# A change to a kernel

A Trainium2 kernel in Tile for eight cores. Each change is traced through the code before it is run; then its result is given, and at the end why.

## The inputs

From the reference program:

~~~python
kernel_name = 'mk_adj_preln_d1_adj_r2_b2a7dd'
_drawn_inputs = setup_float32
def setup_float32(seed: int=0):
    np.random.seed(seed)
    _w = jnp.asarray
    def _rec_inputs():
        import jax
        import jax.numpy as jnp
        _gk = jax.random.key(0)
        x = 7.22e-05 + 1 * jax.random.normal(jax.random.fold_in(_gk, 1), (4096, 512), jnp.float32)
        _a = jax.random.bernoulli(jax.random.fold_in(_gk, 2), 0.00195312, (4096, 4096))
        _a = jnp.logical_or(_a, jnp.swapaxes(_a, -1, -2))
        _a = jnp.logical_or(_a, jnp.eye(4096, dtype=bool))
        _af = _a.astype(jnp.float32)
        adj = _af
        return (x, adj)
    x, adj = _rec_inputs()
    def _L0_gnn_setup():
        import jax, jax.numpy as jnp
        import numpy as np
        N = 4096
        D = 512
        key = jax.random.key(0)
        ks = jax.random.split(key, 13)
        w_scale = 1.0 / np.sqrt(D)
        inp = {'query': jax.random.normal(ks[0], (N, D), dtype=jnp.float32), 'key': jax.random.normal(ks[1], (N, D), dtype=jnp.float32), 'value': jax.random.normal(ks[2], (N, D), dtype=jnp.float32), 'adj_matrix': jax.random.randint(ks[3], (N, N), 0, 2).astype(jnp.float32), 'Wq': jax.random.normal(ks[4], (D, D), dtype=jnp.float32) * w_scale, 'bq': jax.random.normal(ks[5], (D,), dtype=jnp.float32) * 0.01, 'Wk': jax.random.normal(ks[6], (D, D), dtype=jnp.float32) * w_scale, 'bk': jax.random.normal(ks[7], (D,), dtype=jnp.float32) * 0.01, 'Wv': jax.random.normal(ks[8], (D, D), dtype=jnp.float32) * w_scale, 'bv': jax.random.normal(ks[9], (D,), dtype=jnp.float32) * 0.01, 'Wm': jax.random.normal(ks[10], (D, D), dtype=jnp.float32) * w_scale, 'bm': jax.random.normal(ks[11], (D,), dtype=jnp.float32) * 0.01}
        return inp
    _L0_gnn_all = _L0_gnn_setup()
    _L0_gnn_in = {k: v for k, v in _L0_gnn_all.items() if k in ('key', 'value', 'Wq', 'bq', 'Wk', 'bk', 'Wv', 'bv', 'Wm', 'bm')}
    del _L0_gnn_all
    return {'x': x, 'adj': adj, 'L0_gnn_key': _L0_gnn_in['key'], 'L0_gnn_value': _L0_gnn_in['value'], 'L0_gnn_Wq': _L0_gnn_in['Wq'], 'L0_gnn_bq': _L0_gnn_in['bq'], 'L0_gnn_Wk': _L0_gnn_in['Wk'], 'L0_gnn_bk': _L0_gnn_in['bk'], 'L0_gnn_Wv': _L0_gnn_in['Wv'], 'L0_gnn_bv': _L0_gnn_in['bv'], 'L0_gnn_Wm': _L0_gnn_in['Wm'], 'L0_gnn_bm': _L0_gnn_in['bm']}
def setup_float32(seed=0):
    import zlib
    import numpy as np
    out = dict(_drawn_inputs(seed))
    spreads = {}
    factors = {'L0_gnn_bq': 64.0, 'L0_gnn_bk': 64.0, 'L0_gnn_bv': 6.089, 'L0_gnn_bm': 5.69}
    for name, (base, spread) in spreads.items():
        noise = np.random.default_rng([zlib.crc32(name.encode()), seed]).standard_normal(out[name].shape)
        drawn = base * np.exp(spread * noise) if base else spread * noise
        out[name] = jnp.asarray(drawn.astype(out[name].dtype))
    for name, factor in factors.items():
        out[name] = (out[name] * factor).astype(out[name].dtype)
    return out
def setup_inputs():
    return {k: jnp.asarray(v).astype(jnp.bfloat16) for k, v in setup_float32(0).items()}
~~~

## The kernel

This version passes the check below.

~~~python
from contextlib import ExitStack
import concourse.bass as bass
from concourse import mybir
from concourse.libnrt import PhysicalAddress, get_dma_mask_from_physical, logical_to_physical_core_id
from concourse.bass_isa import ReduceOp
from concourse.masks import make_identity
BF = mybir.dt.bfloat16
F32 = mybir.dt.float32
ACT = mybir.ActivationFunctionType
ALU = mybir.AluOpType
AX = mybir.AxisListType
N, D, P, R = 4096, 512, 128, 8
ROWS = N // R
NT = ROWS // P
DC = D // P
MC = N // P
OC = D // R
MW = 1024
NEG = -1e9
SCALE = 1.0 / 64.0 / NEG
THR = 1e-5 / 1e9
EPS = 1e-5
def input_shard_spec():
    rows = ("core_a", "core_b", "hbm")
    return {"x": (rows, None), "adj": (rows, None), "L0_gnn_Wm": (rows, None), "L0_gnn_bm": (rows,)}
def kernel(tc, ins, outs):
    nc = tc.nc
    x, adj = ins["x"], ins["adj"]
    key, value = ins["L0_gnn_key"], ins["L0_gnn_value"]
    Wq, Wk, Wv, Wm = (ins["L0_gnn_W" + c] for c in "qkvm")
    bq, bk, bv, bm = (ins["L0_gnn_b" + c] for c in "qkvm")
    out = outs[0]
    groups = [list(range(R))]
    with (
        tc.sbuf_pool(name="const", bufs=1) as cp,
        tc.sbuf_pool(name="small", bufs=2) as sp,
        tc.sbuf_pool(name="hp", bufs=4) as hp,
        tc.psum_pool(name="ps_s", bufs=2) as ps_s,
        tc.psum_pool(name="ps_u", bufs=2) as ps_u,
        ExitStack() as stage,
    ):
        ps_m = stage.enter_context(tc.psum_pool(name="ps_m", bufs=2))
        xs = cp.tile([P, NT, D], BF, name="xs")
        wqk = cp.tile([P, 2, DC, D], BF, name="wqk")
        wq, wk = wqk[:, 0], wqk[:, 1]
        wv = cp.tile([P, DC, D], BF, name="wv")
        wmT = cp.tile([P, DC, OC], BF, name="wmT")
        keyT = cp.tile([P, DC, N], BF, name="keyT")
        adjs = cp.tile([P, NT, N], BF, name="adjs")
        vals = cp.tile([P, MC, D], BF, name="vals")
        bcol = cp.tile([P, 3, DC], BF, name="bcol")
        bm_row = cp.tile([1, OC], BF, name="bm_row")
        tbs = [cp.tile([P, N], F32, name=f"tb{t}") for t in range(NT)]
        order = tc.manual_schedule(
            engines={
                mybir.EngineType.PE, mybir.EngineType.DVE, mybir.EngineType.Activation, mybir.EngineType.SP
            }
        )
        order.__enter__()
        warm = cp.tile([P, D], BF, name="warm")
        nc.vector.memset(warm[:], 0.0)
        brow = cp.tile([3 * DC, P], BF, name="brow")
        def load_x(t, n=1):
            nc.sync.dma_start(
                out=xs[:, t : t + n, :], in_=x[t * P : (t + n) * P, :].rearrange("(t p) d -> p t d", p=P)
            )
        def load_w(w, W, c, n):
            nc.sync.dma_start(out=w[:, c : c + n, :], in_=W[c * P : (c + n) * P, :].rearrange("(c p) d -> p c d", p=P))
        load_w(wq, Wq, 0, 1)
        load_w(wk, Wk, 0, 1)
        load_x(0)
        load_w(wk, Wk, 1, 1)
        load_w(wq, Wq, 1, 1)
        load_w(wq, Wq, 2, 2)
        load_w(wk, Wk, 2, 2)
        load_x(1)
        for i, b in enumerate((bq, bk, bv)):
            nc.gpsimd.dma_start(out=brow[i * DC : (i + 1) * DC, :], in_=b.rearrange("(c p) -> c p", p=P))
        adj_r = adj.rearrange("(t p) m -> p t m", p=P)
        def transpose_key(g):
            cols = slice(g * 512, (g + 1) * 512)
            nc.sync.dma_start_transpose(out=keyT[:, :, cols], in_=key[cols, :])
        def load_adj01(g):
            cols = slice(g * 512, (g + 1) * 512)
            nc.sync.dma_start(out=adjs[:, 0:2, cols], in_=adj_r[:, 0:2, cols])
        load_x(2, 2)
        for g in range(2):
            transpose_key(g)
            load_adj01(g)
        def load_adj(t, half, eng=nc.sync):
            cols = slice(half * 2048, half * 2048 + 2048)
            eng.dma_start(out=adjs[:, t, cols], in_=adj_r[:, t, cols])
        val_r = value.rearrange("(c p) d -> p c d", p=P)
        def load_value(g):
            nc.sync.dma_start(out=vals[:, g * 2 : g * 2 + 4, :], in_=val_r[:, g * 2 : g * 2 + 4, :])
        ident = cp.tile([P, P], BF, name="ident")
        make_identity(nc, ident[:])
        nc.gpsimd.dma_start(out=bm_row[:], in_=bm[None, :])
        ones = cp.tile([1, P], BF, name="ones")
        nc.gpsimd.memset(ones[:], 1.0)
        epst = cp.tile([P, 1], F32, name="epst")
        nc.vector.memset(epst[:], EPS)
        hT = cp.tile([P, DC, 2 * P], BF, name="hT")
        mv = cp.tile([P, NT, 2], F32, name="mv")
        rstd = cp.tile([P, NT], F32, name="rstd")
        nmr = cp.tile([P, NT], F32, name="nmr")
        sts = [None] * NT
        def stats_part(t, g, n, of):
            if g == 0:
                sts[t] = hp.tile([P, of, 6], F32, name="st")
            for i in range(g, g + n):
                nc.vector.bn_stats(out=sts[t][:, i, :], in_=xs[:, t, i * D // of : (i + 1) * D // of])
        def deviation(t):
            nc.vector.bn_aggr(out=mv[:, t, :], in_=sts[t][:])
            if t >= 2:
                tt = slice(t, t + 1)
                nc.gpsimd.tensor_scalar(out=nmr[:, tt], in0=mv[:, t, 0:1], scalar1=-1.0, scalar2=None, op0=ALU.mult)
        def root(t):
            tt = slice(t, t + 1)
            nc.scalar.activation(out=rstd[:, tt], in_=mv[:, t, 1:2], func=ACT.Sqrt, bias=epst[:], scale=1.0)
        hs = [None] * 2
        h23 = cp.tile([P, 2, D], BF, name="h23")
        hT23 = cp.tile([P, 2, DC, P], BF, name="hT23")
        def invert(t):
            tt = slice(t, t + 1)
            nc.vector.reciprocal(out=rstd[:, tt], in_=rstd[:, tt])
        def normalize(t):
            tt = slice(t, t + 1)
            if t >= 2:
                nc.gpsimd.tensor_tensor(out=nmr[:, tt], in0=nmr[:, tt], in1=rstd[:, tt], op=ALU.mult)
                nc.scalar.activation(
                    out=h23[:, t - 2, :], in_=xs[:, t, :], func=ACT.Relu, bias=nmr[:, tt], scale=rstd[:, tt]
                )
                return
            hs[t] = hp.tile([P, D], BF, name="h")
            nc.vector.tensor_scalar(
                out=hs[t][:], in0=xs[:, t, :], scalar1=mv[:, t, 0:1], scalar2=rstd[:, tt],
                op0=ALU.subtract, op1=ALU.mult,
            )
        def transpose_h(t):
            pt = ps_s.tile([P, DC, P], BF, name="pt", tag="ps")
            for c in range(DC):
                nc.tensor.transpose(pt[:, c, :], hs[t][:, c * P : (c + 1) * P], ident[:])
            tt = slice(t * P, (t + 1) * P)
            if t == 0:
                nc.scalar.activation(out=hT[:, :, tt], in_=pt[:], func=ACT.Relu)
            else:
                nc.vector.tensor_scalar(out=hT[:, :, tt], in0=pt[:], scalar1=0.0, scalar2=None, op0=ALU.max)
        pw = ps_s.tile([P, D], F32, name="pw", tag="ps")
        def keep_warm(n, w=D):
            for _ in range(n):
                nc.tensor.matmul(pw[:, 0:w], warm[:, 0:P], warm[:, 0:w], start=True, stop=True)
        m1 = cp.tile([P, DC, D], BF, name="m1")
        bcols = cp.tile([P, 2 * DC], F32, name="bcols")
        w1 = cp.tile([P, DC], BF, name="w1")
        bqk = cp.tile([P, DC], F32, name="bqk")
        bqk_sum = cp.tile([P, 1], F32, name="bqk_sum")
        qT = cp.tile([P, DC, ROWS], BF, name="qT")
        crow = cp.tile([P, NT], F32, name="crow")
        pm = [None] * DC
        def m1_part(f, cs):
            if cs[0] == 0:
                pm[f] = (ps_u if f < 2 else ps_m).tile([P, D], F32, name="pm", tag="pu" if f < 2 else "m")
            for c in cs:
                nc.tensor.matmul(
                    pm[f][:], wq[:, c, f * P : (f + 1) * P], wk[:, c, :], start=c == 0, stop=c == DC - 1
                )
        def m1_evac(f):
            (nc.vector.tensor_copy if f == 1 else nc.scalar.copy)(out=m1[:, f, :], in_=pm[f][:])
        def bias_columns():
            pb = ps_s.tile([P, 2 * DC], F32, name="pb", tag="ps")
            for w, b, k in ((wk, 0, 0), (wq, 1, DC)):
                for i in range(DC):
                    for c in range(DC):
                        nc.tensor.matmul(
                            pb[:, k + i : k + i + 1], w[:, c, i * P : (i + 1) * P], bcol[:, b, c : c + 1],
                            start=c == 0, stop=c == DC - 1,
                        )
            nc.vector.tensor_scalar(out=bcols[:], in0=pb[:], scalar1=SCALE, scalar2=None, op0=ALU.mult)
            nc.vector.tensor_copy(out=w1[:], in_=pb[:, DC : 2 * DC])
        def project_q(t):
            tt = slice(t * P, (t + 1) * P)
            pq = (ps_u if t < 2 else ps_m).tile([P, DC, P], F32, name="pq", tag="pu" if t < 2 else "m")
            for i in range(DC):
                for c in range(DC):
                    nc.tensor.matmul(
                        pq[:, i, :], m1[:, c, i * P : (i + 1) * P], hT[:, c, tt] if t < 2 else hT23[:, t - 2, c, :],
                        start=c == 0, stop=c == DC - 1,
                    )
            nd = DC if t < 2 else 2
            nc.vector.scalar_tensor_tensor(
                out=qT[:, 0:nd, tt], in0=pq[:, 0:nd, :], scalar=SCALE,
                in1=bcols[:, 0:nd].unsqueeze(2).to_broadcast([P, nd, P]), op0=ALU.mult, op1=ALU.add,
            )
            for i in range(nd, DC):
                nc.scalar.activation(
                    out=qT[:, i, tt], in_=pq[:, i, :], func=ACT.Identity, bias=bcols[:, i : i + 1], scale=SCALE
                )
        def row_const(t):
            tt = slice(t * P, (t + 1) * P)
            pc = (ps_m if t < 2 else ps_u).tile([P, 1], F32, name="pc", tag="m" if t < 2 else "pu")
            for c in range(DC):
                nc.tensor.matmul(
                    pc[:], hT[:, c, tt] if t < 2 else hT23[:, t - 2, c, :], w1[:, c : c + 1],
                    start=c == 0, stop=c == DC - 1,
                )
            nc.vector.tensor_scalar(
                out=crow[:, t : t + 1], in0=pc[:], scalar1=SCALE, scalar2=bqk_sum[:],
                op0=ALU.mult, op1=ALU.add,
            )
        keep_warm(5)
        keep_warm(1, 128)
        stats_part(0, 0, 1, 1)
        deviation(0)
        root(0)
        invert(0)
        normalize(0)
        for f in range(DC):
            m1_part(f, (0,))
        m1_part(0, (1,))
        pbt = ps_s.tile([P, 3 * DC], BF, name="pbt", tag="ps")
        nc.tensor.transpose(pbt[:], brow[:], ident[0 : 3 * DC, 0 : 3 * DC])
        nc.vector.tensor_copy(out=bcol[:].rearrange("p a b -> p (a b)"), in_=pbt[:])
        nc.gpsimd.tensor_tensor(out=bqk[:], in0=bcol[:, 0, :], in1=bcol[:, 1, :], op=ALU.mult)
        nc.gpsimd.tensor_tensor(out=bqk[:, 0:2], in0=bqk[:, 0:2], in1=bqk[:, 2:4], op=ALU.add)
        nc.gpsimd.tensor_tensor(out=bqk[:, 0:1], in0=bqk[:, 0:1], in1=bqk[:, 1:2], op=ALU.add)
        nc.gpsimd.partition_all_reduce(bqk_sum[:], bqk[:, 0:1], P, ReduceOp.add)
        nc.gpsimd.tensor_scalar(out=bqk_sum[:], in0=bqk_sum[:], scalar1=SCALE, scalar2=None, op0=ALU.mult)
        for f in range(1, DC):
            m1_part(f, (1,))
        transpose_h(0)
        stats_part(1, 0, 1, 1)
        deviation(1)
        m1_part(0, (2, 3))
        m1_evac(0)
        root(1)
        m1_part(1, (2, 3))
        m1_evac(1)
        invert(1)
        normalize(1)
        m1_part(2, (2, 3))
        m1_evac(2)
        m1_part(3, (2, 3))
        m1_evac(3)
        stats_part(2, 0, 1, 1)
        deviation(2)
        bias_columns()
        transpose_h(1)
        root(2)
        invert(2)
        normalize(2)
        stats_part(3, 0, 1, 1)
        deviation(3)
        root(3)
        project_q(0)
        invert(3)
        normalize(3)
        project_q(1)
        row_const(0)
        row_const(1)
        bvb = cp.tile([P, DC, P], BF, name="bvb")
        nc.gpsimd.tensor_copy(out=bvb[:], in_=bcol[:, 2, :].unsqueeze(2).to_broadcast([P, DC, P]))
        sm = cp.tile([P, NT, 2], F32, name="sm")
        rs = cp.tile([P, NT], F32, name="rs")
        mx = cp.tile([P, NT, 4], F32, name="mx")
        def magnitude(t, g):
            cols = slice(g * MW, (g + 1) * MW)
            nc.scalar.activation(out=adjs[:, t, cols], in_=tbs[t][:, cols], func=ACT.Abs)
        def scores(t, m0, w=MW, pool=ps_s, mag=True):
            if w < MW and m0 % MW == 0:
                head[t] = ps_s.tile([P, MW], F32, name="ps", tag="ps")
            off = m0 % MW
            ps = head[t][:, off : off + w] if w < MW else pool.tile([P, w], F32, name="ps", tag="ps")
            for s in range(0, w, 512):
                for c in range(DC):
                    nc.tensor.matmul(
                        ps[:, s : s + 512], qT[:, c, t * P : (t + 1) * P], keyT[:, c, m0 + s : m0 + s + 512],
                        start=c == 0, stop=c == DC - 1,
                    )
            cols = slice(m0, m0 + w)
            nc.vector.scalar_tensor_tensor(
                out=tbs[t][:, cols], in0=ps[:], scalar=crow[:, t : t + 1], in1=adjs[:, t, cols],
                op0=ALU.add, op1=ALU.mult,
            )
            if w == MW and mag:
                magnitude(t, m0 // MW)
        def flag(t, g):
            f = adjs[:, t, g * MW : (g + 1) * MW]
            nc.vector.tensor_scalar(out=f, in0=f, scalar1=THR, scalar2=None, op0=ALU.is_lt)
        def fill(t, g):
            cols = slice(g * MW, (g + 1) * MW)
            tb = tbs[t][:, cols]
            nc.vector.tensor_tensor_reduce(
                out=tb, in0=adjs[:, t, cols], in1=tb, op0=ALU.add, op1=ALU.max,
                scale=NEG, scalar=-3e38, accum_out=mx[:, t, g : g + 1],
            )
        pT = [tb[:].bitcast(BF)[:, 0:N].rearrange("p (c n) -> p c n", n=P) for tb in tbs]
        nms = [None] * NT
        def row_max(t):
            nms[t] = sp.tile([P, 1], F32, name="nm")
            nc.vector.tensor_reduce(out=nms[t][:], in_=mx[:, t, :], axis=AX.X, op=ALU.max, negate=True)
        def softmax_half(t, k):
            if k == 0 and nms[t] is None:
                row_max(t)
            cols = slice(k * (N // 2), (k + 1) * (N // 2))
            nc.scalar.activation(
                out=adjs[:, t, cols], in_=tbs[t][:, cols], func=ACT.Exp, bias=nms[t][:], scale=1.0,
                accum_out=sm[:, t, k : k + 1],
            )
            nc.sync.dma_start_transpose(
                out=pT[t][:, k * (MC // 2) : (k + 1) * (MC // 2), :], in_=adjs[:, t, cols]
            )
        def softmax(t):
            softmax_half(t, 0)
            softmax_half(t, 1)
        def row_scale(t):
            tt = slice(t, t + 1)
            nc.vector.tensor_tensor(out=rs[:, tt], in0=sm[:, t, 0:1], in1=sm[:, t, 1:2], op=ALU.add)
            nc.vector.reciprocal(out=rs[:, tt], in_=rs[:, tt])
        m2 = wqk[:].rearrange("p a c d -> p (a c d)")[:, 0 : R * (DC + 1) * OC].rearrange(
            "p (r c f) -> p r c f", r=R, f=OC
        )
        m2_mine = cp.tile([P, DC + 1, OC], BF, name="m2_mine")
        def combine_out():
            p2 = ps_u.tile([P, DC + 1, OC], F32, name="p2", tag="pu")
            for i in range(DC + 1):
                for c in range(DC):
                    lhsT = wv[:, c, i * P : (i + 1) * P] if i < DC else bvb[:, c, :]
                    nc.tensor.matmul(
                        p2[:, i, :], lhsT, wmT[:, c, :], start=c == 0, stop=i < DC and c == DC - 1
                    )
            nc.tensor.matmul(p2[:, DC, :], ones[:], bm_row[:], start=False, stop=True)
            nc.scalar.copy(out=m2_mine[:], in_=p2[:])
            with tc.collective(replica_groups=groups, shared_outs=[m2], sems=1) as cc:
                inc = cc.remote_dma_broadcast_einops(
                    m2.rearrange("p r c f -> p r (c f)"), m2_mine[:].rearrange("p c f -> p (c f)"),
                    remote_sem=cc.sems[0], repeat="R p f -> S p R f",
                )
                cc.wait_inc(cc.sems[0], inc, acquire=[m2])
        head = [None] * 2
        scores(0, 0, 512)
        transpose_key(2)
        load_adj01(2)
        nc.sync.dma_start_transpose(
            out=hT23[:].rearrange("p t c n -> p (t c) n"), in_=h23[:].rearrange("p t d -> p (t d)")
        )
        for g in range(3, 6):
            transpose_key(g)
            load_adj01(g)
        transpose_key(6)
        nc.sync.dma_start(out=adjs[:, 2, 0:MW], in_=adj_r[:, 2, 0:MW])
        transpose_key(7)
        load_adj01(6)
        load_adj01(7)
        nc.sync.dma_start_transpose(out=wmT[:], in_=Wm[:, :])
        nc.sync.dma_start(out=wv[:], in_=Wv.rearrange("(c p) d -> p c d", p=P))
        nc.sync.dma_start(out=adjs[:, 2, MW : 2 * MW], in_=adj_r[:, 2, MW : 2 * MW])
        load_value(0)
        load_value(2)
        scores(1, 0, 512)
        nc.scalar.activation(out=warm[:, 0:1], in_=epst[:], func=ACT.Exp)
        scores(0, 512, 512)
        scores(1, 512, 512)
        magnitude(0, 0)
        magnitude(1, 0)
        scores(0, 1024, 512)
        scores(1, 1024, 512)
        flag(0, 0)
        project_q(2)
        row_const(2)
        flag(1, 0)
        fill(0, 0)
        project_q(3)
        row_const(3)
        scores(0, 1536, 512)
        magnitude(0, 1)
        scores(1, 1536, 512)
        magnitude(1, 1)
        fill(1, 0)
        flag(0, 1)
        fill(0, 1)
        stage.close()
        ps_x = stage.enter_context(tc.psum_pool(name="ps_x", bufs=1))
        scores(0, 2048)
        flag(1, 1)
        scores(1, 2048, pool=ps_x, mag=False)
        magnitude(1, 2)
        flag(0, 2)
        fill(0, 2)
        scores(2, 0, mag=False)
        scores(0, 3072)
        scores(1, 3072, pool=ps_x, mag=False)
        flag(0, 3)
        fill(0, 3)
        row_max(0)
        fill(1, 1)
        combine_out()
        load_adj(2, 1, nc.scalar)
        softmax_half(0, 0)
        load_value(4)
        magnitude(1, 3)
        load_adj(3, 0, nc.scalar)
        flag(1, 2)
        softmax_half(0, 1)
        load_value(6)
        load_adj(3, 1)
        xb = tbs[0][:, N // 2 :].rearrange("p (t d) -> p t d", d=D)
        def out_bias(t):
            nc.vector.tensor_tensor(
                out=xb[:, t, :].rearrange("p (r f) -> p r f", f=OC),
                in0=xs[:, t, :].rearrange("p (r f) -> p r f", f=OC), in1=m2[:, :, DC, :], op=ALU.add,
            )
        pus = [None] * NT
        def pv(t, g, n=4):
            if g == 0:
                pus[t] = ps_u.tile([P, D], F32, name="pu", tag="pu")
            for c in range(g * 2, (g + n) * 2):
                nc.tensor.matmul(pus[t][:], pT[t][:, c, :], vals[:, c, :], start=c == 0, stop=c == MC - 1)
        us, uTs = [None] * NT, [None] * NT
        def u_evac(t):
            us[t] = sp.tile([P, D], BF, name="u")
            nc.scalar.activation(out=us[t][:], in_=pus[t][:], func=ACT.Copy, scale=rs[:, t : t + 1])
        def u_transpose(t):
            uTs[t] = sp.tile([P, DC, P], BF, name="uT")
            nc.sync.dma_start_transpose(out=uTs[t][:], in_=us[t][:])
        dst = out.rearrange("(r t p) f -> t p r f", r=R, t=NT)
        o = wv
        def project_out(t):
            po = ps_m.tile([P, D], F32, name="po", tag="m")
            for c in range(DC):
                nc.tensor.matmul(po[:], uTs[t][:, c, :], m2[:, :, c, :], start=c == 0, stop=c == DC - 1)
            if t == 0:
                nc.vector.tensor_tensor(out=o[:, t, :], in0=po[:], in1=xb[:, t, :], op=ALU.add)
            else:
                finish(t, po, slice(0, D))
        puT = {}
        def pvT(t, d, parts=(0, 1)):
            if 0 in parts:
                pool, tag = (ps_m, "m") if (t, d) in ((1, 1), (1, 2)) else (ps_u, "pu")
                puT[t, d] = pool.tile([P, P], F32, name="put", tag=tag)
            pu = puT[t, d]
            for c in range(parts[0] * MC // 2, (parts[-1] + 1) * MC // 2):
                nc.tensor.matmul(
                    pu[:], vals[:, c, d * P : (d + 1) * P], pT[t][:, c, :], start=c == 0, stop=c == MC - 1
                )
            if 1 not in parts:
                return
            if d == 0:
                uTs[t] = sp.tile([P, DC, P], BF, name="uT")
            copy = nc.vector.tensor_copy if (t == 1 and d > 0) or (t == NT - 1 and d == DC - 1) else nc.scalar.copy
            copy(out=uTs[t][:, d, :], in_=pu[:])
        def finish(t, po, cols):
            nc.vector.scalar_tensor_tensor(
                out=o[:, t, cols], in0=po[:], scalar=rs[:, t : t + 1], in1=xb[:, t, cols],
                op0=ALU.mult, op1=ALU.add,
            )
        H = D // 2
        pos = [None] * 2
        def project_last(c, k):
            if c == 0:
                pos[k] = ps_s.tile([P, H], F32, name="poh", tag="ps")
            nc.tensor.matmul(
                pos[k][:], uTs[3][:, c, :], m2[:, k * R // 2 : (k + 1) * R // 2, c, :],
                start=c == 0, stop=c == DC - 1,
            )
            if c == DC - 1:
                finish(3, pos[k], slice(k * H, (k + 1) * H))
        load_value(8)
        magnitude(2, 0)
        scores(2, 1024)
        fill(1, 2)
        scores(2, 2048)
        flag(1, 3)
        fill(1, 3)
        softmax_half(1, 0)
        load_value(10)
        load_value(12)
        load_value(14)
        softmax_half(1, 1)
        row_scale(0)
        scores(2, 3072, pool=ps_x)
        stage.close()
        ps_m = stage.enter_context(tc.psum_pool(name="ps_n", bufs=2))
        scores(3, 0)
        flag(2, 0)
        fill(2, 0)
        flag(2, 1)
        fill(2, 1)
        scores(3, 1024)
        flag(2, 2)
        fill(2, 2)
        pv(0, 0)
        flag(2, 3)
        fill(2, 3)
        softmax(2)
        scores(3, 2048)
        pv(0, 4)
        flag(3, 0)
        fill(3, 0)
        scores(3, 3072)
        flag(3, 1)
        fill(3, 1)
        pv(0, 8, 2)
        pvT(1, 0, (0,))
        pvT(1, 1, (0,))
        pv(0, 10, 2)
        pvT(1, 2, (0,))
        pv(0, 12)
        flag(3, 2)
        fill(3, 2)
        flag(3, 3)
        fill(3, 3)
        u_evac(0)
        u_transpose(0)
        pvT(1, 0, (1,))
        softmax(3)
        pvT(1, 1, (1,))
        row_scale(1)
        for t in range(NT):
            out_bias(t)
        pvT(1, 2, (1,))
        pvT(1, 3)
        project_out(0)
        row_scale(2)
        pvT(2, 0)
        project_out(1)
        pvT(2, 1)
        pvT(2, 2)
        pvT(2, 3)
        row_scale(3)
        pvT(3, 0)
        project_out(2)
        pvT(3, 1)
        pvT(3, 2)
        pvT(3, 3)
        for c, k in ((0, 0), (1, 0), (2, 0), (0, 1), (3, 0), (1, 1), (2, 1), (3, 1)):
            project_last(c, k)
        order.__exit__(None, None, None)
        every = keyT[:].rearrange("p t (r f) -> p t r f", r=R)
        halves = [slice(k * H, (k + 1) * H) for k in range(2)]
        pieces = [((0, 1), range(1, R), halves), ((2,), range(1, R), halves)]
        pieces += [((3,), senders, [w]) for w in halves for senders in (range(1, 3), range(3, 5), range(5, R))]
        with tc.collective(replica_groups=groups, shared_outs=[keyT[:]], sems=len(pieces)) as cc:
            for arm in tc.SwitchCoreId([mybir.EngineType.Pool, mybir.EngineType.SP], n=256):
                rank = arm.logical % R
                ranks = [
                    logical_to_physical_core_id(arm.logical - rank + r, arm.node_id_4 & 1, trn_type="TRN2")
                    for r in range(R)
                ]
                root = PhysicalAddress.from_phys(ranks[0])
                if rank == 0:
                    cc.wait_entry_barrier(synchronizes=[])
                    for i, (sem, (ts, senders, cols)) in enumerate(zip(cc.sems, pieces)):
                        if i in (0, 2):
                            own = slice(0, 2) if i == 0 else slice(2, 4)
                            nc.sync.dma_start(out=dst[own, :, 0, :].rearrange("t p f -> p t f"), in_=o[:, own, :])
                        total = sum(get_dma_mask_from_physical(ranks[r], ranks[0]).bit_count() for r in senders)
                        total *= len(ts)
                        span = slice(senders[0], senders[-1] + 1)
                        wide = slice(cols[0].start, cols[-1].stop)
                        cc.wait_inc(sem, total, acquire=[every[:, ts[0] : ts[-1] + 1, span, wide]])
                        for t in ts:
                            for w in cols:
                                nc.sync.dma_start(out=dst[t][:, span, w], in_=every[:, t, span, w])
                    continue
                for sem, (ts, senders, cols) in zip(cc.sems, pieces):
                    for t in ts if rank in senders else ():
                        wide = slice(cols[0].start, cols[-1].stop)
                        cc.remote_dma(
                            every[:, t, rank, wide], o[:, t, wide], remote_sem=sem, pid=root.pnc,
                            routing_id=root.rid, dma_engine_mask=get_dma_mask_from_physical(ranks[rank], ranks[0]),
                        )
~~~

## The check

Each version is built for the chip and then run in the instruction-level simulator with its race detector on. The run must end, and the outputs must be finite and agree with the reference within bounds. A version can fail by a data race, a semaphore race, a deadlock, NaN or inf, wrong values, a read of memory that it has not written, or a refusal by the build. The simulator fills memory that was never written with NaN and refuses most reads of bytes that still belong to an earlier tile. Tile gives a tile its slot at its first write; tiles of one tag take their slots in the order in which the code first writes them, while other ready work may be reordered; a deadlock over slots is found when the kernel is built.

## Change 1, to the kernel above

~~~diff
--- before.py
+++ after.py
@@ -2,7 +2,6 @@
 import concourse.bass as bass
 from concourse import mybir
 from concourse.libnrt import PhysicalAddress, get_dma_mask_from_physical, logical_to_physical_core_id
-from concourse.bass_isa import ReduceOp
 from concourse.masks import make_identity
 BF = mybir.dt.bfloat16
 F32 = mybir.dt.float32
@@ -152,9 +151,9 @@
                 nc.tensor.matmul(pw[:, 0:w], warm[:, 0:P], warm[:, 0:w], start=True, stop=True)
         m1 = cp.tile([P, DC, D], BF, name="m1")
         bcols = cp.tile([P, 2 * DC], F32, name="bcols")
-        w1 = cp.tile([P, DC], BF, name="w1")
         bqk = cp.tile([P, DC], F32, name="bqk")
-        bqk_sum = cp.tile([P, 1], F32, name="bqk_sum")
+        one_col = cp.tile([P, 1], BF, name="one_col")
+        nc.gpsimd.memset(one_col[:], 1.0)
         qT = cp.tile([P, DC, ROWS], BF, name="qT")
         crow = cp.tile([P, NT], F32, name="crow")
         pm = [None] * DC
@@ -177,7 +176,6 @@
                             start=c == 0, stop=c == DC - 1,
                         )
             nc.vector.tensor_scalar(out=bcols[:], in0=pb[:], scalar1=SCALE, scalar2=None, op0=ALU.mult)
-            nc.vector.tensor_copy(out=w1[:], in_=pb[:, DC : 2 * DC])
         def project_q(t):
             tt = slice(t * P, (t + 1) * P)
             pq = (ps_u if t < 2 else ps_m).tile([P, DC, P], F32, name="pq", tag="pu" if t < 2 else "m")
@@ -196,18 +194,25 @@
                 nc.scalar.activation(
                     out=qT[:, i, tt], in_=pq[:, i, :], func=ACT.Identity, bias=bcols[:, i : i + 1], scale=SCALE
                 )
+        gs = [None] * NT
+        def weighted_sum(t):
+            acc = hp.tile([P, P], F32, name="acc")
+            gs[t] = hp.tile([P, P], BF, name="gs")
+            for c in range(DC):
+                h = hT[:, c, t * P : (t + 1) * P] if t < 2 else hT23[:, t - 2, c, :]
+                w = bcols[:, DC + c : DC + c + 1]
+                if c == 0:
+                    nc.gpsimd.tensor_scalar(
+                        out=acc[:], in0=h, scalar1=w, scalar2=bqk[:, 0:1], op0=ALU.mult, op1=ALU.add
+                    )
+                else:
+                    nc.gpsimd.scalar_tensor_tensor(
+                        out=acc[:] if c < DC - 1 else gs[t][:], in0=h, scalar=w, in1=acc[:], op0=ALU.mult, op1=ALU.add
+                    )
         def row_const(t):
-            tt = slice(t * P, (t + 1) * P)
             pc = (ps_m if t < 2 else ps_u).tile([P, 1], F32, name="pc", tag="m" if t < 2 else "pu")
-            for c in range(DC):
-                nc.tensor.matmul(
-                    pc[:], hT[:, c, tt] if t < 2 else hT23[:, t - 2, c, :], w1[:, c : c + 1],
-                    start=c == 0, stop=c == DC - 1,
-                )
-            nc.vector.tensor_scalar(
-                out=crow[:, t : t + 1], in0=pc[:], scalar1=SCALE, scalar2=bqk_sum[:],
-                op0=ALU.mult, op1=ALU.add,
-            )
+            nc.tensor.matmul(pc[:], gs[t][:], one_col[:], start=True, stop=True)
+            nc.vector.tensor_copy(out=crow[:, t : t + 1], in_=pc[:])
         keep_warm(5)
         keep_warm(1, 128)
         stats_part(0, 0, 1, 1)
@@ -222,10 +227,9 @@
         nc.tensor.transpose(pbt[:], brow[:], ident[0 : 3 * DC, 0 : 3 * DC])
         nc.vector.tensor_copy(out=bcol[:].rearrange("p a b -> p (a b)"), in_=pbt[:])
         nc.gpsimd.tensor_tensor(out=bqk[:], in0=bcol[:, 0, :], in1=bcol[:, 1, :], op=ALU.mult)
-        nc.gpsimd.tensor_tensor(out=bqk[:, 0:2], in0=bqk[:, 0:2], in1=bqk[:, 2:4], op=ALU.add)
-        nc.gpsimd.tensor_tensor(out=bqk[:, 0:1], in0=bqk[:, 0:1], in1=bqk[:, 1:2], op=ALU.add)
-        nc.gpsimd.partition_all_reduce(bqk_sum[:], bqk[:, 0:1], P, ReduceOp.add)
-        nc.gpsimd.tensor_scalar(out=bqk_sum[:], in0=bqk_sum[:], scalar1=SCALE, scalar2=None, op0=ALU.mult)
+        for c in range(1, DC):
+            nc.gpsimd.tensor_tensor(out=bqk[:, 0:1], in0=bqk[:, 0:1], in1=bqk[:, c : c + 1], op=ALU.add)
+        nc.gpsimd.tensor_scalar(out=bqk[:, 0:1], in0=bqk[:, 0:1], scalar1=SCALE, scalar2=None, op0=ALU.mult)
         for f in range(1, DC):
             m1_part(f, (1,))
         transpose_h(0)
@@ -256,8 +260,8 @@
         invert(3)
         normalize(3)
         project_q(1)
-        row_const(0)
-        row_const(1)
+        weighted_sum(0)
+        weighted_sum(1)
         bvb = cp.tile([P, DC, P], BF, name="bvb")
         nc.gpsimd.tensor_copy(out=bvb[:], in_=bcol[:, 2, :].unsqueeze(2).to_broadcast([P, DC, P]))
         sm = cp.tile([P, NT, 2], F32, name="sm")
@@ -338,6 +342,7 @@
                 )
                 cc.wait_inc(cc.sems[0], inc, acquire=[m2])
         head = [None] * 2
+        row_const(0)
         scores(0, 0, 512)
         transpose_key(2)
         load_adj01(2)
@@ -357,7 +362,10 @@
         nc.sync.dma_start(out=adjs[:, 2, MW : 2 * MW], in_=adj_r[:, 2, MW : 2 * MW])
         load_value(0)
         load_value(2)
+        row_const(1)
         scores(1, 0, 512)
+        weighted_sum(2)
+        weighted_sum(3)
         nc.scalar.activation(out=warm[:, 0:1], in_=epst[:], func=ACT.Exp)
         scores(0, 512, 512)
         scores(1, 512, 512)
~~~

### Trace

**1. The hunks in order.**
- The import of `ReduceOp` goes.
- `w1` and `bqk_sum` go. `one_col` [128,1] bf16 arrives with a GpSimd memset.
- `bias_columns` loses the copy of `pb[:, DC : 2 * DC]` into `w1`.
- `weighted_sum` is new: `hp` tiles `acc` (fp32 [128,128]) and `gs` (bf16 [128,128]), four GpSimd instructions a call, reading `hT` or `hT23`, `bcols` and `bqk`.
- `row_const` becomes one matmul into `pc` (same pools and tags) and one VectorE copy to `crow`.
- The `bqk` reduction becomes three column adds and a scaling in place; `partition_all_reduce` goes.
- `weighted_sum(0)` and `(1)` replace `row_const(0)` and `(1)`.
- `row_const(0)` moves to just before `scores(0, 0, 512)`, `row_const(1)` to just before `scores(1, 0, 512)`; `weighted_sum(2)` and `(3)` follow the latter.

**2. Removed names.** Is anything still reading them? `ReduceOp` occurred only in the removed `partition_all_reduce`. `w1` was read only by the old `row_const` matmul, `bqk_sum` only by its `tensor_scalar` and by the removed GpSimd scaling. The local `tt` in `row_const` is no longer used. No dangling name remains.

**3. `one_col`.** The memset writes all 128 partitions of 1.0 in bf16. Its first reader is the matmul in `row_const(0)`, much later, under the same name; Tile adds the wait.

**4. The `bqk` loop.** The product fills columns 0..3. At c=1 column 0 becomes b0+b1, at c=2 it gains b2, at c=3 it gains b3. The scaling then gives, in each partition p, SCALE times the sum over c of bq·bk. Could consecutive GpSimd instructions read stale bytes? The skill page on GPSIMD warns about partitions that a different core wrote. Here every instruction reads and writes partition p from partition p, so the same core serves it, and Tile tracks the dependency anyway. The cross-partition sum is left to the matmul.

**5. `weighted_sum`, values.** `hT[:, c, rows]` has feature c·128+p on partition p and rows on the free axis. In `bias_columns` the second triple `(wq, 1, DC)` puts column block i of Wq against bk at `pb[:, 4+i]`, and `bcols[:] = pb * SCALE` covers all eight columns.
- c=0: `acc = h0 * bcols[:,4] + bqk[:,0]`.
- c=1: `acc = h1 * bcols[:,5] + acc`; c=2 likewise with column 6.
- c=3: `c < DC - 1` is false, so `gs[t] = h3 * bcols[:,7] + acc`.

The constant enters once per partition. The matmul `gs.T @ one_col` sums over the 128 partitions, giving [128 rows, 1] = SCALE·(h·Wq-bk) + SCALE·Σ bq·bk. The old formula was SCALE times the same dot product plus `bqk_sum`, which was scaled too. No factor is lost or doubled.

**6. Rounding.** Is bf16 `gs` too coarse? SCALE is about -1.6e-11; bf16 has the exponent range of fp32, so nothing underflows. Previously `w1` was bf16; now the 128 partial sums are, each with relative error up to about 2^-8. Besides, `crow` is the same for all unmasked entries of a row: `fill` makes them `tb * NEG`, and softmax removes a common shift. Only the `THR` test, at 1e-5 in score units, could notice. The effect on outputs is negligible.

**7. Operand legality.** GpSimd operands are all SBUF: `hT`, `hT23`, `bcols`, `bqk`, `acc`, `gs`. The only PSUM tile, `pc`, is read by VectorE, and the skill page on PSUM denies PSUM to GpSimd alone among these. The two pointer scalars are both fp32 [128,1]. All operands start at partition 0. The Trainium skill does not say whether GpSimd takes `scalar_tensor_tensor`; the printed code uses it only on VectorE. This remains a small open risk. The matmul has bf16 on both sides, K=128, M=128, N=1, with `start=True, stop=True`, so no stale `has_written` bit matters. The bf16 output of an elementwise instruction is no accumulation.

**8. SBUF space.** `hp` has four buffers a tag: `acc` adds 4·512 = 2048 bytes and `gs` 4·256 = 1024. The total per partition:
- `xs` 4096, `wqk` 8192, `wv` 4096, `wmT` 512: 16896.
- `keyT`, `adjs`, `vals`: 98304, making 115200. `tbs` 65536: 180736.
- `bm_row` 128, `warm` 1024, `brow`, `ident`, `ones` 768: 182656.
- `hT`, `h23`, `hT23` 6144; `m1` 4096; `qT` 4096: 196992.
- `bvb` 1024, `m2_mine` 640: 198656.
- `sp`: `u` 2048, `uT` 2048, `nm` 64: 202816.
- `hp`: `h` 4096, `st` 128: 207040.
- Small tiles padded to 32 bytes (`bcol`, `epst`, `mv`, `rstd`, `nmr`, `bcols`, `bqk`, `one_col`, `crow`, `sm`, `rs`, and `mx` at 64): 416, so 207456.
- `acc` and `gs`: 210528.

The limit of about 208 KiB is about 212,800, so about 2,300 bytes remain. Any scratch inside `make_identity` is not printed.

**9. Slots.** `acc` and `gs` are each created four times with four buffers, so no slot is reused. `pc` for t=0,1 takes tag `m` after `pm[2]` and `pm[3]`, both evacuated by ScalarE copies earlier. `project_q(2)` and `(3)` then take `m` after the `crow` copies, each of which VectorE issues before the scores of its own t. `pc` for t=2,3 takes `pu` after `pq` 0 and 1, as in the order before. Tag order is unchanged, and no other `m` or `pu` tile comes between the old and new positions of `row_const(0)` and `(1)`.

**10. Deadlock.** PE, DVE, ScalarE and SP run in code order; Pool does not. Take PE at `row_const(0)`: it waits for `gs[0]`, which needs `hT` for t=0, `bcols` and `bqk`, all from PE, DVE and ScalarE work issued earlier. `row_const(1)` needs `hT` for t=1, from `transpose_h(1)`, earlier too. At `row_const(2)`, PE waits for `gs[2]`, which needs `hT23`. That DMA is issued on SP after two key transposes and adjacency loads, and waits for `h23`, made by `normalize(2)` and `(3)` on ScalarE from Pool's `nmr`. None of these waits for `row_const(2)`. On SP, the entries in front are loads and transposes into fresh tiles. The removed blocks carry no hand-written wait.

Could Pool be held by the collective before `weighted_sum(3)`? Its send needs `m2_mine`, hence PE past `row_const(3)`, hence `gs[3]`, so that send cannot precede it in a valid order. The first collective's readiness concerns `wqk`, whose last readers are in `bias_columns`; `weighted_sum` does not touch it.

**11. Reads before writes.** `weighted_sum(2)` is in the code after the `hT23` transpose, and `scores(0, 0, 512)` after the copy into `crow[:, 0:1]`; `scores(1, 0, 512)` follows `row_const(1)`. For t=2,3, `scores(2, 0)` comes after `row_const(2)`. Each writer precedes its reader, so Tile records true dependencies.

**12. Weighing.** The riskiest new access is the Pool read of `hT23` in `weighted_sum(2)`, closed by the earlier `nc.sync.dma_start_transpose(out=hT23[:]...)`. Left over are the unconfirmed GpSimd instruction and the thinner SBUF margin, both refusals by the build if they bite. The forecast is a pass.

Verdict before the run: it passes the check (chance of passing: 85 in 100).

### Result

The version was refused by the build.

~~~text
ValueError: I-323: Engine Pool is invalid for TensorScalarPtr instruction. Must be DVE. A scalar_tensor_tensor runs only on the Vector engine (DVE), and the compiler refuses the program. Use nc.vector.scalar_tensor_tensor
~~~

## Trying a fix

Step 7 left this open: the message refuses the `nc.gpsimd.scalar_tensor_tensor` that `weighted_sum` issues for c = 1 to 3, since Pool may not run it. A repair needs the multiply and the add as two Pool instructions, which keeps the sum off VectorE.

~~~diff
--- before.py
+++ after.py
@@ -196,4 +196,5 @@
                 )
         gs = [None] * NT
+        prod = cp.tile([P, P], F32, name="prod")
         def weighted_sum(t):
             acc = hp.tile([P, P], F32, name="acc")
@@ -207,6 +208,7 @@
                     )
                 else:
-                    nc.gpsimd.scalar_tensor_tensor(
-                        out=acc[:] if c < DC - 1 else gs[t][:], in0=h, scalar=w, in1=acc[:], op0=ALU.mult, op1=ALU.add
+                    nc.gpsimd.tensor_scalar(out=prod[:], in0=h, scalar1=w, scalar2=None, op0=ALU.mult)
+                    nc.gpsimd.tensor_tensor(
+                        out=acc[:] if c < DC - 1 else gs[t][:], in0=prod[:], in1=acc[:], op=ALU.add
                     )
         def row_const(t):
~~~

No `scalar_tensor_tensor` is left on Pool. The c = 0 `tensor_scalar` with pointer scalars was issued before the refused instruction and was not named, so the new one-pointer form is likely accepted. `prod` is fp32, so the sum keeps its precision, and Tile orders its reuse. It takes 512 bytes, leaving about 1,800 of the about 2,300 counted in step 8. A hidden space limit or pointer restriction is the remaining risk. Chance of passing: 86 in 100.

The patched version passed the check.

The run confirms that Pool takes both new instructions, and the kept `tensor_scalar` with two pointer scalars, and that the values stay within bounds; the patched version was not run on a chip. The patch cures the fault for the check. It keeps the weighted sum on Pool, at seven instructions a call in place of four, and the single `prod` makes each product after the first wait for the previous add. Two Pool instructions were not the only repair: the message itself offers `nc.vector.scalar_tensor_tensor`, which would have put the sum on VectorE.

## Why change 1 failed

An instruction is legal only on an engine that has it, and `scalar_tensor_tensor`, used here to fuse a multiply by a scalar with an add of a second tensor, belongs to the Vector engine alone. The rule comes from the message. Before the change, VectorE ran every `scalar_tensor_tensor`, and Pool's arithmetic was limited to forms that it accepts. Twelve of the refused instructions stood in the four calls; the message does not say which is met first.

On a chip. The build refuses this version, so no program exists and nothing reaches a chip.

The trace in hindsight. Step 7 reached the right line and let it go. It noted that "the printed code uses it only on VectorE" and called this "a small open risk", yet the chance was set at 85. The printed kernel carried a hint: each of its `scalar_tensor_tensor` calls, in `project_q`, `scores` and `finish`, is on `nc.vector`, while Pool's elementwise calls are `tensor_tensor`, `tensor_scalar`, `tensor_copy` and `memset`. This does not prove the rule, but the instruction was new to its engine and nothing closed it, so it deserved the main weight.

Step 12 listed the unconfirmed instruction only among what was left over and forecast a pass; that forecast was false. Step 10 has two slips that decided nothing: `bqk` is made by Pool from `bcol`, not by PE, DVE or ScalarE, and three key transposes and three `load_adj01` loads, not two key transposes, stand on SP before the `hT23` transpose. The space total of step 8 decided nothing; the patched version fitted with 512 bytes more.

To carry over. When a change moves arithmetic to GpSimd, check each instruction kind against that engine: `scalar_tensor_tensor` is refused on Pool whatever its two operations, so split it, as here into `tensor_scalar` and `tensor_tensor`, or keep it on the Vector engine.
